# A change to a kernel

A Trainium2 kernel in Tile. Each change is traced through the code before it is run; then its result is given, and at the end why.

## The inputs

From the reference program:

~~~python
kernel_name = 'mk_adaln_attn_ffn_d1_seqx_r4_f3e687'
~~~

The reference program's inputs, by name, type and shape:

~~~text
x: float32 [4, 512, 512]
fside_BxSxS_0: float32 [4, 512, 512]
cond_512: float32 [4, 128]
L0_cond_w: float32 [512]
L0_cond_u: float32 [512]
L0_attn_Wq: float32 [512, 2048]
L0_attn_Wk: float32 [512, 2048]
L0_attn_Wv: float32 [512, 2048]
L0_attn_Wo: float32 [2048, 512]
L0_attn_betas: float32 [1, 16, 1, 128]
L0_cond2_w: float32 [512]
L0_cond2_u: float32 [512]
L0_ffn_W1: float32 [2048, 512]
L0_ffn_W2: float32 [512, 2048]
L0_ffn_W3: float32 [2048, 512]
~~~

## The kernel

This version passes the check below.

~~~python
import math
from contextlib import ExitStack, nullcontext
import concourse.bass as bass
import concourse.tile as tile
from concourse import mybir
from concourse._compat import with_exitstack
F32 = mybir.dt.float32
FR = mybir.dt.float32r
AF = mybir.ActivationFunctionType
ALU = mybir.AluOpType
AX = mybir.AxisListType
PSUM = bass.MemoryType.PSUM
DRAM = bass.MemoryType.DRAM
P = 128
NB, T, C = 4, 512, 512
NC = C // P
H = 16
NG = H // 2
NS = T // P
HID = 2048
DQ = 32
NH = HID // P
EXP30 = math.exp(30.0)
BIG = 3e38
EXP_LN_SET = 6
NJ = 16
NI = P // NJ
HB = 8
LATER = 150
GH = 2
STEP = 2
@with_exitstack
def tile_block(
    ctx: ExitStack,
    tc: tile.TileContext,
    xT: bass.AP,
    xB: bass.AP,
    fT: bass.AP,
    condT: bass.AP,
    cw: bass.AP,
    betas: bass.AP,
    wqk: bass.AP,
    wv: bass.AP,
    wo: bass.AP,
    w13: bass.AP,
    w2: bass.AP,
    had: bass.AP,
    eyes: bass.AP,
    mask: bass.AP,
    outT: bass.AP,
):
    nc = tc.nc
    V, S, G = nc.vector, nc.scalar, nc.gpsimd
    class Queue:
        fixed, last = False, None
        def put(self, r):
            if self.fixed and self.last is not None:
                tc.add_manual_dep(
                    r.ins,
                    self.last.name,
                    mybir.DependencyInfo(mybir.DependencyClass.NoSync, mybir.DependencyReason.DATA),
                    reason="order of the products",
                )
            self.last = r.ins
            return r
        def matmul(self, *a, **k):
            return self.put(nc.tensor.matmul(*a, **k))
        def transpose(self, *a, **k):
            return self.put(nc.tensor.transpose(*a, **k))
    PE = Queue()
    scale = 1.0 / math.sqrt(P)
    def dma(out, in_):
        return nc.sync.dma_start(out=out, in_=in_)
    class later:
        def __init__(self, n):
            self.n = n
        def __enter__(self):
            self.p = tc.cur_priority
            tc.cur_priority = self.p + self.n
        def __exit__(self, *a):
            tc.cur_priority = self.p
    S.add_instruction(
        mybir.InstLoadActFuncSet(
            name=nc.get_next_instruction_name(), engine=S.engine, ins=[], outs=[], act_func_set_id=EXP_LN_SET
        )
    )
    const = ctx.enter_context(tc.tile_pool(name="const", bufs=1))
    dram = ctx.enter_context(tc.tile_pool(name="park", bufs=1, space=DRAM))
    park2 = dram.tile([NB, P, NC, 2, NS, P // 2], F32, name="park2")
    parka = dram.tile([NB, P, NC, T], F32, name="parka")
    parkx = dram.tile([NB, P, NC, T], F32, name="parkx")
    parky = dram.tile([NB, P, NC, T], F32, name="parky")
    parkw = dram.tile([NH, P, C // DQ, DQ], F32, name="parkw")
    parkh = dram.tile([C // DQ, P, NH, DQ], F32, name="parkh")
    parkb = dram.tile([2, H * P], F32, name="parkb")
    condt = const.tile([P, NB], F32, name="condt")
    dma(condt, condT)
    cws = const.tile([P, 4, NC], F32, name="cws")
    dma(cws, cw)
    eye = const.tile([P, 2, P], F32, name="eye")
    ident, perm = eye[:, 0, :], eye[:, 1, :]
    masks = const.tile([P, P], F32, name="masks")
    mz0 = const.tile([P, P + 1], F32, name="mz0")
    V.memset(mz0[:, 0:P], 0.0)
    V.memset(mz0[:, P : P + 1], -1.0 / P)
    def sigmoid(out, in_):
        S.activation(out, in_, AF.Exp, scale=-1.0)
        V.tensor_scalar(out, out, 1.0, None, ALU.add)
        V.reciprocal(out, out)
    tf = const.tile([P, NB], F32, name="tf")
    cb = const.tile([P, NB], F32, name="cb")
    hb = const.tile([P, NB], F32, name="hb")
    dec = const.tile([P, 2, NB, NC], F32, name="dec")
    rest = const.tile([P, 2, NB, NC], F32, name="rest")
    with tc.tile_pool(name="ini", bufs=1) as ini, tc.tile_pool(
        name="inip", bufs=1, space=PSUM
    ) as inip:
        ones = ini.tile([P, P], F32, name="ones")
        V.memset(ones, 1.0)
        ps = inip.tile([P, NB], F32, name="ps_tf")
        PE.matmul(ps, ones, condt, start=True, stop=True)
        sigmoid(tf, ps)
        V.tensor_scalar(cb, tf, -0.2, -0.8, ALU.mult, ALU.add)
        V.tensor_scalar(hb, tf, 0.5, 0.5, ALU.mult, ALU.add)
        ew = ini.tile([P, 2, NC], F32, name="ew")
        S.activation(ew, cws[:, 0:2, :], AF.Exp)
        S.activation(ew, ew, AF.Exp, scale=-1.0)
        for i in range(2):
            for b in range(NB):
                V.tensor_scalar(dec[:, i, b, :], ew[:, i, :], hb[:, b : b + 1], None, ALU.mult)
        lo = ini.tile([P, 2, NB, NC], F32, name="lo")
        V.tensor_scalar(lo, dec, -1.0, 1.0, ALU.mult, ALU.add)
        V.scalar_tensor_tensor(rest, dec, 1.0, lo, ALU.add, ALU.mult)
    def split(hi, lo, src, eng_hi, eng_lo):
        if eng_hi is S:
            S.copy(hi, src)
        else:
            eng_hi.tensor_copy(hi, src)
        eng_lo.tensor_tensor(lo, src, hi.bitcast(F32), ALU.subtract)
    attn = ExitStack()
    apool = attn.enter_context(tc.tile_pool(name="acts", bufs=1))
    cpool = None
    def wkv(pool, b, c, which, done):
        dcol = dec[:, which, b, c : c + 1]
        d_bc = dcol.to_broadcast([P, T])
        kt = pool.tile([P, T], F32, name="kt")
        dma(kt, fT[b, :, c, :])
        e = pool.tile([P, T], F32, name="e")
        S.activation(e, kt, AF.Exp)
        eu = pool.tile([P, T], F32, name="eu")
        S.activation(eu, kt, AF.Exp, bias=cws[:, 2 + which, c : c + 1])
        V.tensor_scalar(e, e, EXP30, None, ALU.min)
        ev = pool.tile([P, T], F32, name="ev")
        G.tensor_tensor(ev, e, kt, ALU.mult)
        last = pool.tile([P, 2], F32, name="last")
        for n, x in enumerate((e, ev)):
            V.tensor_tensor_scan(x, d_bc, x, 0.0, ALU.mult, ALU.add)
            V.tensor_tensor(last[:, n : n + 1], x[:, T - 1 : T], dcol, ALU.mult)
            S.mul(x, x, rest[:, which, b, c : c + 1])
            V.tensor_tensor_scan(x[:, ::-1], d_bc, x[:, ::-1], last[:, n : n + 1], ALU.mult, ALU.add)
        if pool is cpool:
            mark = V.tensor_scalar(eu, eu, EXP30, None, ALU.min)
            G.tensor_tensor(e, e, eu, ALU.add)
            G.tensor_tensor(eu, eu, kt, ALU.mult)
        else:
            V.scalar_tensor_tensor(e, eu, EXP30, e, ALU.min, ALU.add)
            mark = V.scalar_tensor_tensor(eu, eu, EXP30, kt, ALU.min, ALU.mult)
        G.tensor_tensor(ev, ev, eu, ALU.add)
        done(ev, e, eu, kt)
        return mark.ins
    def ratio(num, den, y, b):
        S.activation(y, den, AF.Ln)
        S.activation(y, y, AF.Exp, scale=-1.0)
        G.tensor_tensor(den, den, y, ALU.mult)
        V.scalar_tensor_tensor(y, den, 2.0, y, ALU.subtract, ALU.mult)
        V.scalar_tensor_tensor(num, num, cb[:, b : b + 1], y, ALU.mult, ALU.mult)
    def cond1(pool, b, c, done):
        def fin(num, den, y, kt):
            xt = kt if pool is cpool else pool.tile([P, T], F32, name="xt")
            dma(xt, xT[b, :, c, :])
            S.activation(xt, xt, AF.Exp, scale=-1.0)
            G.tensor_scalar(xt, xt, 1.0, 1.0, ALU.add, ALU.mult)
            V.scalar_tensor_tensor(den, den, 1e-8, xt, ALU.max, ALU.mult)
            V.tensor_scalar(den, den, BIG, None, ALU.min)
            ratio(num, den, y, b)
            done(num)
        return wkv(pool, b, c, 0, fin)
    def cond2_pre(pool, b, c):
        def fin(num, den, y, kt):
            V.tensor_scalar(den, den, 1e-8, BIG, ALU.max, ALU.min)
            ratio(num, den, y, b)
            nv = num.rearrange("p (s half r) -> p s half r", s=NS, half=2)
            for half in range(2):
                dma(park2[b - b % 2 + half, :, c, b % 2], nv[:, :, half, :])
        return wkv(pool, b, c, 1, fin)
    def w2_products(pool, ps_pool, hads, q):
        raw = pool.tile([P, NH, DQ], F32, name="w2raw")
        dma(raw, w2[q])
        ps = ps_pool.tile([P, NH, DQ], F32, name="big")
        nc.tensor.matmul(ps, hads, raw, start=True, stop=True)
        a = pool.tile([P, NH, DQ], F32, name="w2out")
        S.mul(a, ps, 1.0 / math.sqrt(HID))
        dma(parkh[q], a)
    def w2_sums(q):
        a = cpool.tile([P, NH, DQ], F32, name="kt")
        dma(a, parkh[q])
        o = cpool.tile([P, NH, DQ], F32, name="ev")
        for st in range(4):
            s = 1 << st
            av = a.rearrange("p (n two s) d -> p n two (s d)", two=2, s=s)
            ov = o.rearrange("p (n two s) d -> p n two (s d)", two=2, s=s)
            G.tensor_tensor(ov[:, :, 0], av[:, :, 0], av[:, :, 1], ALU.add)
            G.tensor_tensor(ov[:, :, 1], av[:, :, 0], av[:, :, 1], ALU.subtract)
            a, o = o, a
        dma(parkw[:, :, q, :].rearrange("j p d -> p j d"), a)
    wp = attn.enter_context(tc.tile_pool(name="w", bufs=1))
    jp = attn.enter_context(tc.tile_pool(name="job", bufs=2))
    rp = attn.enter_context(tc.tile_pool(name="raw", bufs=1))
    def load_split(src, name, pool, bufs, eng):
        hi = pool.tile([P, 1024], FR, name=name + "hi", bufs=bufs)
        lo = pool.tile([P, 1024], FR, name=name + "lo", bufs=bufs)
        for i in range(4):
            cols = bass.ts(i, T // 2)
            raw = rp.tile([P, T // 2], F32, name="raw", bufs=4)
            dma(raw, src[:, cols])
            split(hi[:, cols], lo[:, cols], raw, eng, G)
        return hi, lo
    def load_group(g, eng=V, extra=None):
        ws = {}
        def more(bufs):
            return (extra, 1) if extra else (wp, bufs)
        def qk(i, pool, bufs):
            w = load_split(wqk[2 * g + i].rearrange("p a c k -> p (a c k)"), "qk", pool, bufs, eng)
            ws[f"qk{i}"] = [t.rearrange("p (a c k) -> p a c k", a=2, c=NC) for t in w]
        qk(0, wp, 3)
        w = load_split(wv[g].rearrange("p c k -> p (c k)"), "v", *more(1), eng)
        ws["v"] = [t.rearrange("p (c k) -> p c k", c=NC) for t in w]
        qk(1, *more(3))
        for i, n in enumerate(("nbe", "omb")):
            t = wp.tile([P, 2 * P], F32, name=n, bufs=2)
            dma(t, parkb[i : i + 1, 256 * g : 256 * g + 256].to_broadcast([P, 256]))
            ws[n] = t.rearrange("p (h v) -> p h v", h=2)
        return ws
    def three(ps, pairs, first=True, last=True):
        n = 3 * len(pairs)
        i = 0
        for (lh, ll), (rh, rl) in pairs:
            for l, r in ((lh, rh), (lh, rl), (ll, rh)):
                PE.matmul(ps, l, r, start=first and i == 0, stop=last and i == n - 1)
                i += 1
    def value_tiles(out):
        vt = jp.tile([P, NS, 2, P + 1], F32, name="vt")
        vs = jp.tile([P, NS, 2, P], F32, name="vs")
        out += [vt, vs]
        G.memset(vt[:, :, :, P : P + 1], -1.0)
        return vt, vs
    def keep_values(ws, tp, ps, vt, vs):
        S.copy(vt[:, 2 * tp : 2 * tp + 2, :, 0:P], ps)
        G.tensor_tensor(
            vs[:, 2 * tp : 2 * tp + 2],
            vt[:, 2 * tp : 2 * tp + 2, :, 0:P],
            ws["omb"][:, None, :, :].to_broadcast([P, 2, 2, P]),
            ALU.mult,
        )
    def keep_projection(which, ps, out):
        full = jp.tile([P, T], F32, name="qk"[which] + "T")
        S.copy(full, ps)
        part = slice(P, T) if which == 0 else slice(0, T - P)
        sg = jp.tile([P, T - P], F32, name="qk"[which] + "s", bufs=3)
        S.activation(sg, full[:, part], AF.Exp)
        V.tensor_scalar(sg, sg, 1.0, None, ALU.min)
        V.scalar_tensor_tensor(sg, full[:, part], 1.0, sg, ALU.add, ALU.max)
        out += [full, sg.rearrange("p (s t) -> p s t", t=P)]
    def first_job(pool, ws, ahi, alo, v, qk):
        vp = [pool.tile([P, 2, 2, P], F32, name=f"v{tp}") for tp in range(NS // 2)]
        qp = [[pool.tile([P, T], F32, name=f"qk{i}{which}") for which in range(2)] for i in range(2)]
        for c in range(NC):
            for tp in range(NS // 2):
                for i in range(2):
                    tsl = bass.ts(2 * tp + i, P)
                    three(
                        vp[tp][:, i].rearrange("p h v -> p (h v)"),
                        [((ahi[:, c, tsl], alo[:, c, tsl]), [w[:, c, :] for w in ws["v"]])],
                        first=c == i == 0,
                        last=c == NC - 1 and i == 1,
                    )
            for i in range(2):
                for which in (1, 0):
                    three(
                        qp[i][which],
                        [([w[:, which, c, :] for w in ws[f"qk{i}"]], (ahi[:, c, :], alo[:, c, :]))],
                        first=c == 0,
                        last=c == NC - 1,
                    )
        vt, vs = value_tiles(v)
        for i in range(2):
            for which in (1, 0):
                keep_projection(which, qp[i][which], qk[i])
        for tp in range(NS // 2):
            keep_values(ws, tp, vp[tp], vt, vs)
    def values(ws, ahi, alo, out):
        vt, vs = value_tiles(out)
        whi, wlo = ws["v"]
        for tp in range(NS // 2):
            ps = pbig.tile([P, 2, 2, P], F32, name="big")
            for i in range(2):
                tsl = bass.ts(2 * tp + i, P)
                for c in range(NC):
                    three(
                        ps[:, i].rearrange("p h v -> p (h v)"),
                        [((ahi[:, c, tsl], alo[:, c, tsl]), (whi[:, c, :], wlo[:, c, :]))],
                        first=c == 0,
                        last=c == NC - 1,
                    )
                    if (i, c) in ((0, 2), (1, 1)):
                        yield
            keep_values(ws, tp, ps, vt, vs)
            yield
    def project(ws, i, which, ahi, alo, out):
        whi, wlo = ws[f"qk{i}"]
        ps = pbig.tile([P, T], F32, name="big")
        for c in range(NC):
            for n, (l, r) in enumerate(((whi, ahi), (whi, alo), (wlo, ahi))):
                k = 3 * c + n
                PE.matmul(ps, l[:, which, c, :], r[:, c, :], start=k == 0, stop=k == 3 * NC - 1)
                if k in (3, 7):
                    yield
        keep_projection(which, ps, out)
        yield
    def attend(ws, i, vt, vs, kT, ks, qT, qs, ohi, olo):
        yield
        sc = psml.tile([P, NS, P], F32, name="sc")
        for s in range(NS):
            PE.matmul(sc[:, s, :], qT[:, bass.ts(s, P)], kT[:, bass.ts(s, P)], start=True, stop=True)
        pr = jp.tile([P, NS, P], F32, name="pr")
        V.tensor_tensor(pr, sc, masks[:, None, :].to_broadcast([P, NS, P]), ALU.add)
        mx = jp.tile([P, NS], F32, name="mx")
        V.reduce_max(mx, pr, axis=AX.X)
        V.tensor_scalar(mx, mx, -scale, None, ALU.mult)
        sm = jp.tile([P, NS], F32, name="sm")
        for s in range(NS):
            S.activation(
                pr[:, s, :], pr[:, s, :], AF.Exp, bias=mx[:, s : s + 1], scale=scale, accum_out=sm[:, s : s + 1]
            )
        V.reciprocal(sm, sm)
        G.tensor_tensor(pr, pr, sm[:, :, None].to_broadcast([P, NS, P]), ALU.mult)
        kn_ps = psml.tile([P, NS - 1, P], F32, name="tr")
        for s in range(NS - 1):
            PE.transpose(kn_ps[:, s, :], ks[:, s, :], ident)
        kn = jp.tile([P, NS - 1, P], F32, name="kn")
        S.copy(kn, kn_ps)
        yield
        mem = mz0
        ams = []
        for s in range(NS):
            if s > 0:
                n = 2 if s < NS - 1 else 1
                qk_ps = psml.tile([P, 2, P + 1], F32, name="qk")
                if n == 2:
                    PE.matmul(qk_ps[:, 1, :], ks[:, s, :], mem, start=True, stop=True)
                PE.matmul(qk_ps[:, 0, :], qs[:, s - 1, :], mem, start=True, stop=True)
                rd = jp.tile([P, 2], F32, name="rd")
                V.reciprocal(rd[:, 0:n], qk_ps[:, 0:n, P])
                if n == 2:
                    V.scalar_tensor_tensor(
                        vt[:, s, i, 0:P], qk_ps[:, 1, 0:P], rd[:, 1:2], vt[:, s, i, 0:P], ALU.mult, ALU.add
                    )
                am = jp.tile([P, P], F32, name="am", bufs=6)
                V.scalar_tensor_tensor(am, qk_ps[:, 0, 0:P], rd[:, 0:1], ws["nbe"][:, i, :], ALU.mult, ALU.mult)
                ams.append(am)
                yield
            if s < NS - 1:
                up = psml.tile([P, P + 1], F32, name="up")
                PE.matmul(up, kn[:, s, :], vt[:, s, i, :], start=True, stop=True)
                new = jp.tile([P, P + 1], F32, name="mem", bufs=3)
                V.tensor_tensor(new, up, mem, ALU.add)
                mem = new
                yield
            if s == 1:
                pt_ps = psml.tile([P, NS, P], F32, name="tr")
                for t in range(NS):
                    PE.matmul(pt_ps[:, t, :], pr[:, t, :], perm, is_transpose=True, start=True, stop=True)
                pt = jp.tile([P, NS, P], F32, name="pt", bufs=1)
                S.copy(pt, pt_ps)
        yield "out"
        at = psml.tile([P, NS, P], F32, name="at")
        for s in range(NS):
            PE.matmul(at[:, s, :], vs[:, s, i, :], pt[:, s, :], start=True, stop=s == 0)
            if s > 0:
                PE.matmul(at[:, s, :], ams[s - 1], perm, is_transpose=True, start=False, stop=True)
        av = at.rearrange("p s (j i) -> p j s i", j=NJ)
        S.copy(ohi, av)
        V.tensor_tensor(olo, av, ohi.bitcast(F32), ALU.subtract)
    def project_out(k, ohi, olo, lo=0, n=T):
        cols = slice(lo, lo + n)
        for c in range(NC):
            ps = pbig.tile([P, n], F32, name="big")
            for jq in range(4):
                raw = op.tile([P, 4, P], F32, name="wor", bufs=3)
                dma(raw, wo[c, jq])
                whi = op.tile([P, 4, P], FR, name="wohi", bufs=2)
                wlo = op.tile([P, 4, P], FR, name="wolo", bufs=2)
                split(whi, wlo, raw, V, V)
                for i in range(4):
                    j = 4 * jq + i
                    three(
                        ps,
                        [((whi[:, i, :], wlo[:, i, :]), (ohi[:, j, cols], olo[:, j, cols]))],
                        first=j == 0,
                        last=j == NJ - 1,
                    )
                    if n == T or i % 2:
                        yield
            for m in range(lo, lo + n, T // 2):
                part = slice(m, m + T // 2)
                xc = rp.tile([P, T // 2], F32, name="raw", bufs=4)
                dma(xc, xB[k, :, c, part])
                V.tensor_tensor(xc, xc, ps[:, m - lo : m - lo + T // 2], ALU.add)
                dma(parkx[k, :, c, part], xc)
                sg = rp.tile([P, T // 2], F32, name="raw", bufs=4)
                S.activation(sg, xc, AF.Exp, scale=-1.0)
                S.activation(sg, sg, AF.Ln, bias=1.0)
                gate = S.activation(sg, sg, AF.Exp, scale=-1.0)
                b2 = rp.tile([P, T // 2], F32, name="raw", bufs=4)
                dma(b2, park2[k, :, c].rearrange("p b s r -> p (b s r)")[:, part])
                V.tensor_tensor(b2, b2, sg, ALU.mult)
                sent = dma(parky[k, :, c, part], b2)
        return gate.ins, sent.ins
    def act_tiles():
        return (
            apool.tile([P, NC, T], FR, name="hi", bufs=2),
            apool.tile([P, NC, T], FR, name="lo", bufs=2),
        )
    acts = {}
    with (
        tc.tile_pool(name="startx", bufs=1) as sx,
        tc.tile_pool(name="start0", bufs=4) as s0,
        tc.tile_pool(name="startw", bufs=3) as sw,
        tc.tile_pool(name="w2p", bufs=2, space=PSUM) as w2p,
        tc.tile_pool(name="first", bufs=1, space=PSUM) as fps,
    ):
        def betas_and_masks():
            dma(eye, eyes)
            dma(masks, mask)
            row = sw.tile([16, P], F32, name="row", bufs=1)
            dma(row, betas)
            sg = sw.tile([16, P], F32, name="sg", bufs=1)
            sigmoid(sg, row)
            ng = sw.tile([16, P], F32, name="ng", bufs=1)
            om = sw.tile([16, P], F32, name="om", bufs=1)
            V.tensor_scalar(ng, sg, -1.0, None, ALU.mult)
            V.tensor_scalar(om, sg, -1.0, 1.0, ALU.mult, ALU.add)
            dma(parkb[0].rearrange("(h v) -> h v", v=P), ng)
            dma(parkb[1].rearrange("(h v) -> h v", v=P), om)
        for b in range(2):
            hi, lo = acts[b] = act_tiles()
            for c in range(NC):
                with tc.issue_after(mark) if b else nullcontext():
                    m = cond1(s0, b, c, lambda a: split(hi[:, c, :], lo[:, c, :], a, S, V))
                mark = mark if b else m
            if b == 0:
                betas_and_masks()
                weights = {0: load_group(0, S)}
                v1, qk1 = [], [[], []]
                first_job(fps, weights[0], hi, lo, v1, qk1)
                with later(LATER):
                    hads = sw.tile([P, P], F32, name="hads", bufs=1)
                    dma(hads, had)
                    for q in range(C // DQ):
                        w2_products(sw, w2p, hads, q)
                weights[1] = load_group(1, S, sx)
    pbig = attn.enter_context(tc.tile_pool(name="pbig", bufs=3, space=PSUM, reuse_waits="tile"))
    psml = attn.enter_context(tc.tile_pool(name="psml", bufs=1, space=PSUM, reuse_waits="tile"))
    op = attn.enter_context(tc.tile_pool(name="wo", bufs=1, reuse_waits="tile"))
    cpool = attn.enter_context(tc.tile_pool(name="cond", bufs=1))
    opool = attn.enter_context(tc.tile_pool(name="heads", bufs=1, reuse_waits="tile"))
    conds = [lambda b=b, c=c: cond2_pre(cpool, b, c) for b in range(2) for c in range(NC)]
    conds += [
        lambda b=b, c=c: cond1(cpool, b, c, lambda a: dma(parka[b, :, c, :], a)) for b in range(2, NB) for c in range(NC)
    ]
    conds += [lambda b=b, c=c: cond2_pre(cpool, b, c) for b in range(2, NB) for c in range(NC)]
    sums = [lambda q=q: w2_sums(q) for q in range(C // DQ)]
    pend = []
    for n in range(4):
        pend += conds[4 * n : 4 * n + 4] + sums[n : n + 1]
    for n in range(4):
        pend += sums[3 * n + 4 : 3 * n + 6] + conds[16 + 2 * n : 18 + 2 * n] + sums[3 * n + 6 : 3 * n + 7]
    chains = []
    def advance(stop=None):
        for ch in list(chains):
            ch["wait"] -= 1
            if ch["wait"] > 0 or (ch["part"][0] == stop and ch["at"] == "out"):
                continue
            try:
                ch["at"] = next(ch["gen"])
                ch["wait"] = STEP
            except StopIteration:
                chains.remove(ch)
    def run(gen, stop=None):
        for _ in gen:
            advance(stop)
    def flat(t):
        return t.rearrange("p j b s h i -> p j (b s h i)")
    waiting = None
    PE.fixed = True
    for pair in range(2):
        for half in range(2):
            k = 2 * pair + half
            ohi = opool.tile([P, NJ, 2, NS, HB, NI], FR, name="ohi")
            olo = opool.tile([P, NJ, 2, NS, HB, NI], FR, name="olo")
            jobs = [(gg, n) for gg in range(HB // 2) for n in range(2)]
            if k == 0:
                jobs[1:3] = jobs[2:0:-1]
            for gg, n in jobs:
                g = half * HB // 2 + gg
                ahi, alo = acts[2 * pair + n]
                if n == 1 and (pair, g) != (1, NG - 1) and (g + 1) % NG not in weights:
                    weights[(g + 1) % NG] = load_group((g + 1) % NG)
                ws = weights[g] if n == 0 else weights.pop(g)
                ready = k == gg == n == 0
                v = v1 if ready else []
                if not ready:
                    run(values(ws, ahi, alo, v))
                for i in range(2):
                    qk = qk1[i] if ready else []
                    if not ready:
                        run(project(ws, i, 1, ahi, alo, qk))
                        run(project(ws, i, 0, ahi, alo, qk))
                    o = (slice(None), slice(None), n, slice(None), 2 * gg + i, slice(None))
                    gen = attend(ws, i, *v, *qk, ohi[o], olo[o])
                    chains.append(dict(gen=gen, wait=STEP + 6 * (ready and i), at=None, part=(k, n)))
                    if pend and (k > 0 or gg > 1 or gg == n == 1):
                        with later(LATER):
                            pend.pop(0)()
                if waiting:
                    while any(ch["part"][0] < k for ch in chains):
                        advance(k)
                    run(project_out(*waiting), k)
                    waiting = None
                if pair == 0 and g == NG - 1:
                    hi, lo = acts[2 + n] = act_tiles()
                    for c in range(NC):
                        for cols in (slice(0, T // 2), slice(T // 2, T)):
                            a = rp.tile([P, T // 2], F32, name="raw", bufs=4)
                            dma(a, parka[2 + n, :, c, cols])
                            split(hi[:, c, cols], lo[:, c, cols], a, V, G)
            waiting = (k, flat(ohi), flat(olo))
    while any(ch["part"] == (3, 0) for ch in chains):
        advance()
    run(project_out(*waiting, 0, T // 2))
    while chains:
        advance()
    before = tc.cur_priority
    rest_of = project_out(*waiting, T // 2, T // 2)
    while True:
        try:
            next(rest_of)
        except StopIteration as e:
            gate, sent = e.value
            break
    PE.fixed = False
    attn.close()
    fp = ctx.enter_context(tc.tile_pool(name="ffn", bufs=2, reuse_waits="tile"))
    wf = ctx.enter_context(tc.tile_pool(name="wf", bufs=1, reuse_waits="tile"))
    xf = {
        n: ctx.enter_context(tc.tile_pool(name=n, bufs=1, reuse_waits="tile"))
        for n in ("a0", "a1", "y0", "a2", "a3", "y1", "y2", "y3")
    }
    po = ctx.enter_context(tc.tile_pool(name="po", bufs=4, space=PSUM, reuse_waits="tile"))
    pg = ctx.enter_context(tc.tile_pool(name="pg", bufs=2, space=PSUM, reuse_waits="tile"))
    pl = ctx.enter_context(tc.tile_pool(name="pl", bufs=2, space=PSUM, reuse_waits="tile"))
    x1, acts = {}, {}
    def block(b):
        hi = xf[f"a{b}"].tile([P, NC, T], FR, name="hi")
        lo = xf[f"a{b}"].tile([P, NC, T], FR, name="lo")
        x1[b] = xf[f"y{b}"].tile([P, NC, T], F32, name="y")
        for c in range(NC):
            b2 = fp.tile([P, T], F32, name="b2")
            dma(b2, parky[b, :, c, :])
            split(hi[:, c, :], lo[:, c, :], b2, V, G)
        acts[b] = (hi, lo)
    def ffn_weights(hc):
        raw = wf.tile([P, 2, NC, P], F32, name="raw13", bufs=2)
        dma(raw, w13[hc])
        h13 = wf.tile([P, 2, NC, P], FR, name="w13hi", bufs=4)
        l13 = wf.tile([P, 2, NC, P], FR, name="w13lo", bufs=4)
        split(h13, l13, raw, V, G)
        raw = wf.tile([P, NC, P], F32, name="raw2", bufs=2)
        dma(raw.rearrange("p q d -> p (q d)"), parkw[hc].rearrange("p q d -> p (q d)"))
        h2 = wf.tile([P, NC, P], FR, name="w2hi", bufs=4)
        l2 = wf.tile([P, NC, P], FR, name="w2lo", bufs=4)
        split(h2, l2, raw, V, G)
        return (h13, l13), (h2, l2)
    after = tc.cur_priority
    tc.cur_priority = before
    block(0)
    nxt = [ffn_weights(hc) for hc in range(GH)]
    block(1)
    block(2)
    tc.cur_priority = max(after, tc.cur_priority)
    block(3)
    with tc.issue_after(sent):
        for b in range(NB):
            dma(x1[b], parkx[b])
    for g in range(NH // GH):
        w13s, w2s = zip(*nxt)
        if g < NH // GH - 1:
            nxt = [ffn_weights((g + 1) * GH + k) for k in range(GH)]
        for b in range(NB):
            ahi, alo = acts[b]
            hid = []
            for k in range(GH):
                whi, wlo = w13s[k]
                gp = pg.tile([P, T], F32, name="gp")
                three(gp, [((whi[:, 0, c, :], wlo[:, 0, c, :]), (ahi[:, c, :], alo[:, c, :])) for c in range(NC)])
                lp = pl.tile([P, T], F32, name="lp")
                three(lp, [((whi[:, 1, c, :], wlo[:, 1, c, :]), (ahi[:, c, :], alo[:, c, :])) for c in range(NC)])
                gs = fp.tile([P, T], F32, name="gs")
                with tc.issue_after(gate) if g == 0 else nullcontext():
                    S.activation(gs, gp, AF.Silu)
                V.tensor_tensor(gs, gs, lp, ALU.mult)
                hi = fp.tile([P, T], FR, name="hhi", bufs=4)
                lo = fp.tile([P, T], FR, name="hlo", bufs=4)
                split(hi, lo, gs, S, G)
                hid.append((hi, lo))
            for c in range(NC):
                op = po.tile([P, T], F32, name="op")
                three(op, [((w2s[k][0][:, c, :], w2s[k][1][:, c, :]), hid[k]) for k in range(GH)])
                V.tensor_tensor(x1[b][:, c, :], x1[b][:, c, :], op, ALU.add)
                if g == NH // GH - 1:
                    dma(outT[b, :, c, :], x1[b][:, c, :])
def kernel(**inputs):
    import numpy as np
    import concourse.bacc as bacc
    from concourse.bass_utils import run_bass_kernel_spmd
    a = {k: np.asarray(v) for k, v in inputs.items()}
    def chan(x):
        return x.transpose(0, 2, 1).reshape(NB, NC, P, T).transpose(0, 2, 1, 3)
    def blocked(x):
        x = x.reshape(2, 2, P, NC, NS, 2, P // 2)
        return x.transpose(0, 5, 2, 3, 1, 4, 6).reshape(NB, P, NC, T)
    def unblocked(y):
        y = y.reshape(2, 2, P, NC, 2, NS, P // 2)
        return y.transpose(0, 4, 2, 3, 5, 1, 6).reshape(NB, P, NC, T)
    def per_head(w):
        return w.reshape(NC, P, H, P).transpose(2, 1, 0, 3)
    def rows(w):
        return w.reshape(NH, P, NC, P).transpose(0, 3, 2, 1)
    hh = np.array([[1.0]], np.float32)
    for _ in range(7):
        hh = np.block([[hh, hh], [hh, -hh]])
    eye = np.eye(P, dtype=np.float32)
    tri = np.where(np.tril(np.ones((P, P), bool)), 0.0, -1e30).astype(np.float32)
    cols = [a[n].reshape(NC, P).T for n in ("L0_cond_w", "L0_cond2_w", "L0_cond_u", "L0_cond2_u")]
    arrays = {
        "xT": chan(a["x"]),
        "xB": blocked(chan(a["x"])),
        "fT": chan(a["fside_BxSxS_0"]),
        "condT": a["cond_512"].T,
        "cw": np.stack(cols, axis=1),
        "betas": a["L0_attn_betas"].reshape(H, P),
        "wqk": np.stack([per_head(a["L0_attn_Wq"]), per_head(a["L0_attn_Wk"])], axis=2),
        "wv": a["L0_attn_Wv"].reshape(NC, P, NG, 2 * P).transpose(2, 1, 0, 3),
        "wo": a["L0_attn_Wo"].reshape(4, 4, P, NC, P).transpose(3, 0, 2, 1, 4),
        "w13": np.stack([rows(a["L0_ffn_W1"]), rows(a["L0_ffn_W3"])], axis=2),
        "w2": a["L0_ffn_W2"].reshape(C // DQ, DQ, NH, P).transpose(0, 3, 2, 1),
        "had": hh,
        "eyes": np.stack([eye, eye[:, np.arange(P).reshape(NI, NJ).T.reshape(-1)]], axis=1),
        "mask": tri,
    }
    arrays = {k: np.ascontiguousarray(v) for k, v in arrays.items()}
    nc = bacc.Bacc("TRN2", target_bir_lowering=False, num_devices=1, dynamic_dma_scratch_size=2048)
    args = {
        k: nc.dram_tensor(k, v.shape, mybir.dt.from_np(v.dtype), kind="ExternalInput").ap() for k, v in arrays.items()
    }
    args["outT"] = nc.dram_tensor("outT", (NB, P, NC, T), F32, kind="ExternalOutput").ap()
    with tile.TileContext(nc, schedule_with_timeline_sim=True) as tc:
        tile_block(tc, **args)
    r = run_bass_kernel_spmd(nc, [arrays], core_ids=[0])
    got = unblocked(np.asarray(r.results[0]["outT"]))
    return np.ascontiguousarray(got.transpose(0, 3, 2, 1).reshape(NB, T, C))
~~~

## The check

Each version is built for the chip and then run in the instruction-level simulator with its race detector on. The run must end, and the outputs must be finite and agree with the reference within bounds. A version can fail by a data race, a semaphore race, a deadlock, NaN or inf, wrong values, a read of memory that it has not written, or a refusal by the build. The simulator fills memory that was never written with NaN and refuses most reads of bytes that still belong to an earlier tile. Tile gives a tile its slot at its first write; tiles of one tag take their slots in the order in which the code first writes them, while other ready work may be reordered; a deadlock over slots is found when the kernel is built. The race detector takes semaphore waits and drains, with what follows from them, as order. Queue order serves between TensorE's matmuls and transposes, except in the row-tile case below; on another engine it does not order a compute instruction's write after an earlier compute instruction's read, whatever the distance. It also counts as data races, when nothing orders them, two engines on one PSUM bank and 32-partition quadrant, reads included; two matmuls from different row tiles of one tiling mode into one bank and quadrant; and two Pool instructions in which different Q7 cores both read or both write the same 16 partitions, the cores being counted from each operand's start partition. A wait on an engine's compute instruction covers its earlier compute instructions. Most reads of SBUF or PSUM bytes last written under another tensor's name are refused, padding included.

## Change 1, to the kernel above

~~~diff
--- before.py
+++ after.py
@@ -27,8 +27,9 @@
 NI = P // NJ
 HB = 8
 LATER = 150
+HOLD = 4
 GH = 2
-STEP = 2
+WAITS = (2,2,2,4,2,4,1,1,5,1)
 @with_exitstack
 def tile_block(
     ctx: ExitStack,
@@ -250,7 +251,7 @@
                 i += 1
     def value_tiles(out):
         vt = jp.tile([P, NS, 2, P + 1], F32, name="vt")
-        vs = jp.tile([P, NS, 2, P], F32, name="vs")
+        vs = jp.tile([P, NS, 2, P], F32, name="vs", bufs=3)
         out += [vt, vs]
         G.memset(vt[:, :, :, P : P + 1], -1.0)
         return vt, vs
@@ -298,24 +299,22 @@
                 keep_projection(which, qp[i][which], qk[i])
         for tp in range(NS // 2):
             keep_values(ws, tp, vp[tp], vt, vs)
-    def values(ws, ahi, alo, out):
-        vt, vs = value_tiles(out)
+    def values(ws, tp, ahi, alo, vt, vs):
         whi, wlo = ws["v"]
-        for tp in range(NS // 2):
-            ps = pbig.tile([P, 2, 2, P], F32, name="big")
-            for i in range(2):
-                tsl = bass.ts(2 * tp + i, P)
-                for c in range(NC):
-                    three(
-                        ps[:, i].rearrange("p h v -> p (h v)"),
-                        [((ahi[:, c, tsl], alo[:, c, tsl]), (whi[:, c, :], wlo[:, c, :]))],
-                        first=c == 0,
-                        last=c == NC - 1,
-                    )
-                    if (i, c) in ((0, 2), (1, 1)):
-                        yield
-            keep_values(ws, tp, ps, vt, vs)
-            yield
+        ps = pbig.tile([P, 2, 2, P], F32, name="big")
+        for i in range(2):
+            tsl = bass.ts(2 * tp + i, P)
+            for c in range(NC):
+                three(
+                    ps[:, i].rearrange("p h v -> p (h v)"),
+                    [((ahi[:, c, tsl], alo[:, c, tsl]), (whi[:, c, :], wlo[:, c, :]))],
+                    first=c == 0,
+                    last=c == NC - 1,
+                )
+                if (i, c) in ((0, 2), (1, 1)):
+                    yield
+        keep_values(ws, tp, ps, vt, vs)
+        yield
     def project(ws, i, which, ahi, alo, out):
         whi, wlo = ws[f"qk{i}"]
         ps = pbig.tile([P, T], F32, name="big")
@@ -328,7 +327,6 @@
         keep_projection(which, ps, out)
         yield
     def attend(ws, i, vt, vs, kT, ks, qT, qs, ohi, olo):
-        yield
         sc = psml.tile([P, NS, P], F32, name="sc")
         for s in range(NS):
             PE.matmul(sc[:, s, :], qT[:, bass.ts(s, P)], kT[:, bass.ts(s, P)], start=True, stop=True)
@@ -347,7 +345,7 @@
         kn_ps = psml.tile([P, NS - 1, P], F32, name="tr")
         for s in range(NS - 1):
             PE.transpose(kn_ps[:, s, :], ks[:, s, :], ident)
-        kn = jp.tile([P, NS - 1, P], F32, name="kn")
+        kn = jp.tile([P, NS - 1, P], F32, name="kn", bufs=3)
         S.copy(kn, kn_ps)
         yield
         mem = mz0
@@ -368,21 +366,21 @@
                 am = jp.tile([P, P], F32, name="am", bufs=6)
                 V.scalar_tensor_tensor(am, qk_ps[:, 0, 0:P], rd[:, 0:1], ws["nbe"][:, i, :], ALU.mult, ALU.mult)
                 ams.append(am)
-                yield
+                yield "out" if s == NS - 1 else None
             if s < NS - 1:
                 up = psml.tile([P, P + 1], F32, name="up")
                 PE.matmul(up, kn[:, s, :], vt[:, s, i, :], start=True, stop=True)
-                new = jp.tile([P, P + 1], F32, name="mem", bufs=3)
+                new = jp.tile([P, P + 1], F32, name="mem", bufs=4)
                 V.tensor_tensor(new, up, mem, ALU.add)
                 mem = new
                 yield
-            if s == 1:
+            if s == 2:
                 pt_ps = psml.tile([P, NS, P], F32, name="tr")
                 for t in range(NS):
                     PE.matmul(pt_ps[:, t, :], pr[:, t, :], perm, is_transpose=True, start=True, stop=True)
-                pt = jp.tile([P, NS, P], F32, name="pt", bufs=1)
+                pt = jp.tile([P, NS, P], F32, name="pt", bufs=2)
                 S.copy(pt, pt_ps)
-        yield "out"
+                yield
         at = psml.tile([P, NS, P], F32, name="at")
         for s in range(NS):
             PE.matmul(at[:, s, :], vs[:, s, i, :], pt[:, s, :], start=True, stop=s == 0)
@@ -487,18 +485,30 @@
         pend += sums[3 * n + 4 : 3 * n + 6] + conds[16 + 2 * n : 18 + 2 * n] + sums[3 * n + 6 : 3 * n + 7]
     chains = []
     def advance(stop=None):
+        held = 0
         for ch in list(chains):
             ch["wait"] -= 1
-            if ch["wait"] > 0 or (ch["part"][0] == stop and ch["at"] == "out"):
-                continue
-            try:
-                ch["at"] = next(ch["gen"])
-                ch["wait"] = STEP
-            except StopIteration:
-                chains.remove(ch)
+            if ch["part"][0] == stop and ch["at"] == "out":
+                ch["wait"] = max(ch["wait"], 1 + HOLD * held)
+                held += 1
+            elif ch["wait"] <= 0:
+                step(ch)
+    def step(ch):
+        try:
+            ch["at"] = next(ch["gen"])
+            ch["wait"] = WAITS[ch["n"]]
+            ch["n"] += 1
+        except StopIteration:
+            chains.remove(ch)
     def run(gen, stop=None):
         for _ in gen:
             advance(stop)
+    def products(gen):
+        nonlocal waiting
+        if waiting and all(ch["part"][0] > waiting[0] for ch in chains):
+            part, waiting = waiting, None
+            run(project_out(*part), part[0] + 1)
+        run(gen, waiting[0] + 1 if waiting else None)
     def flat(t):
         return t.rearrange("p j b s h i -> p j (b s h i)")
     waiting = None
@@ -520,23 +530,19 @@
                 ready = k == gg == n == 0
                 v = v1 if ready else []
                 if not ready:
-                    run(values(ws, ahi, alo, v))
+                    value_tiles(v)
                 for i in range(2):
                     qk = qk1[i] if ready else []
                     if not ready:
-                        run(project(ws, i, 1, ahi, alo, qk))
-                        run(project(ws, i, 0, ahi, alo, qk))
+                        products(values(ws, i, ahi, alo, *v))
+                        products(project(ws, i, 1, ahi, alo, qk))
+                        products(project(ws, i, 0, ahi, alo, qk))
                     o = (slice(None), slice(None), n, slice(None), 2 * gg + i, slice(None))
                     gen = attend(ws, i, *v, *qk, ohi[o], olo[o])
-                    chains.append(dict(gen=gen, wait=STEP + 6 * (ready and i), at=None, part=(k, n)))
+                    chains.append(dict(gen=gen, wait=WAITS[0] + 5 * (ready and i), n=1, at=None, part=(k, n)))
                     if pend and (k > 0 or gg > 1 or gg == n == 1):
                         with later(LATER):
                             pend.pop(0)()
-                if waiting:
-                    while any(ch["part"][0] < k for ch in chains):
-                        advance(k)
-                    run(project_out(*waiting), k)
-                    waiting = None
                 if pair == 0 and g == NG - 1:
                     hi, lo = acts[2 + n] = act_tiles()
                     for c in range(NC):
~~~

### Trace

1. The hunks in order.
 - Constants: `HOLD = 4` is added and `STEP` becomes `WAITS` (ten numbers).
 - `value_tiles`: tag `vs` goes to 3 slots.
 - `values` now does one `tp` per call, with the tiles passed in; its tag is `big` in `pbig` (3 banks).
 - `attend`: the first `yield` is gone; `kn` has 3 slots, `mem` 4, `pt` 2; the `pt` block moves to `s == 2` with a yield; "out" is yielded at `s == NS - 1`.
 - `advance`/`step`: per-chain waits, and held chains are staggered.
 - `products` is new and starts `project_out` once no old chain is left.
 - Main loop: the first chain is appended after `tp` 0 only, and the block `if waiting: while any(...)` with its drain is removed. This moves the accesses of `project_out` to tags `raw`, `big` and `wor`.

2. Space. Bytes per partition in the attention phase, small tiles padded to 32: const 2528, acts 32768, w 36864, raw 4096, job 56192 (vt 8256, vs 12288, qT and kT 8192, qs and ks 9216, pr 4096, kn 4608, am 3072, mem 2176, pt 4096, small ones 192), wo 14336, cond 8224, heads 65536. The sum is 220544. The Trainium skill gives 224 KiB active; less the 2048 of `dynamic_dma_scratch_size` that is 227328, so it fits. PSUM: `pbig` 3 banks plus sc, tr, qk, up, at makes 8.

3. Index of `WAITS`. `attend` now has steps: 1 softmax and `kn`; 2 `up` s=0; 3 `qk` s=1; 4 `up` s=1; 5 `qk` s=2; 6 `up` s=2; 7 `pt`; 8 `qk` s=3 ("out"); 9 `at`. Eight yields raise `n` from 1 to 9, so the last index read is 8. The waits are 2,2,2,4,2,4,1,1,5; step ages are 2, 4, 6, 10, 12, 16, 17, 18, 23. No index error.

4. Does a chain with i=0 read `vt[:, 2]` before `keep_values` of `tp` 1 writes it? The chain is appended, then `products(values(ws, 1, ...))` gives 3 advances, with `keep_values` traced before the third. Step 5 is at age 12, so the write comes first, unless `project_out` with its 64 yields runs ahead of that call. Where that runs is counted next.

5. When does `products` start `project_out`? Each head has values 3, project 3 and project 3, so 9 advances. At the end of a part, the last chain B (i=1) has just been appended with age 0, and `waiting` is set. In the next part, job (0,0) makes 18 advances, with checks at 0, 3, 6, 9, 12 and 15; B is present at each. Job (0,1), i=0: check at 18 (B there), at 21 (B there), then advances 22 to 24 in `project(ws, 0, 1, ...)`; B ends at 23. The check at 24, before `project(ws, 0, 0, ...)`, finds only chains of the new part. So `project_out` is traced there, in the middle of the second job. At that point the live chains C and D belong to job (0,0), whose `vt` is complete; the question of step 4 is closed by this count.

6. What else has moved relative to `project_out`? Formerly it ran inside job (0,0), before `n == 1`. Now it comes after the head of job (0,1), where `weights[(g + 1) % NG] = load_group((g + 1) % NG)` has been traced. For k=1, g=4 and `load_group(5)` is traced first. Both take `raw` slots: `raw = rp.tile([P, T // 2], F32, name="raw", bufs=4)` in `load_split`, and `xc`, `sg`, `b2` in `project_out`, all under tag "raw" of `rp`.

7. The `raw` order at k=1: four tiles for qk0 of group 5, four for v, four for qk1, then `xc` of `project_out` c=0. Tiles of one tag are first written in code order, so `xc` needs the v tiles to have passed through. A v raw is freed by its `split`, which writes `hi` of tag `vhi`; `*more(1)` gives one slot. That slot holds group 4's v. Its last reader is `values(ws, 1, ...)` of job (0,1), i=1, which is traced after `project_out`. The first qk load can take the third `qk` slot, but qk1 of group 5 needs qk0 of group 4 released, whose last reader is `project(ws, 0, 0, ...)` of this job, also after `project_out`.

8. Can PE run those readers before `project_out` ends? `PE.fixed = True`, and `put` adds a dependency of each product on the previous one, so no. Can `project_out` end without `xc`? It takes a `big` tile for each c: c=0, 1, 2 can occupy the three slots. The tile of c=0 is read only by `V.tensor_tensor(xc, xc, ps[...], ALU.add)`, whose `xc` comes from `dma(xc, xB[k, :, c, part])`, a first write waiting for a `raw` slot. So c=3 cannot get its bank.

9. The cycle: first product of `project_out` c=3 → release of `big` c=0 → `xc` → slots of `raw` → `split` of v of group 5 → release of v of group 4 → `values(ws, 1, ...)` in i=1 → (PE order) product of c=3. Could another order of ready work break it? The four v raws fill all four slots whatever the DMA order, and the tag order keeps `xc` behind them. Group 5's v cannot use the `extra` pool, since only `load_group(1, S, sx)` passes one. The cycle stands on every schedule.

10. Was this absent before? The removed block ran `project_out` in job (0,0), ahead of the `n == 1` load, so its raw tiles preceded the v tiles; the old `values` of the second job followed with no raw need between. That agrees with the earlier pass.

11. Remaining places. `value_tiles` writes the -1 column by `G.memset` before any reader. At k=0 the first two chains use the full `v1`. For `pt`, "tr" is taken by `kn_ps` and `pt_ps` of several chains in one traced order, each evacuated by `S.copy` at once, so nothing is held across yields. The release stagger `1 + HOLD * held` only delays chains; the final `advance()` calls pass `stop=None`, so all end.

12. Weighing: no read before write and no space fault was found, while step 9 gives a certain slot cycle at k=1. A cycle over slots is found when the kernel is built, before any value is computed. The forecast is a deadlock.

Verdict before the run: it deadlocks (chance of passing: 5 in 100).

### Result

The version deadlocked.

~~~text
DeadlockException: Deadlock detected!
Tile omb_4769 (needed by I-4770, InstDMACopy from kernel.py::74) is waiting for a slot of tag 'omb' (without tag= or offset=, a tile's tag is its name) of pool 'w' (bufs=2); all of that tag's slots are held by omb_2920, omb_3650.
Tile vhi_3612 (needed by I-3616, InstTensorCopy from kernel.py::139) is waiting for a slot of tag 'vhi' (without tag= or offset=, a tile's tag is its name) of pool 'w' (bufs=1); all of that tag's slots are held by vhi_2882.
Tile raw_3632 (needed by I-3633, InstDMACopy from kernel.py::74) is waiting for a slot of tag 'raw' (without tag= or offset=, a tile's tag is its name) of pool 'raw' (bufs=4); all of that tag's slots are held by raw_3614, raw_3618, raw_3622, raw_3626.
Tile nbe_4767 (needed by I-4768, InstDMACopy from kernel.py::74) is waiting for a slot of tag 'nbe' (without tag= or offset=, a tile's tag is its name) of pool 'w' (bufs=2); all of that tag's slots are held by nbe_2918, nbe_3648.
Tile vt_4771 (needed by I-4773, InstMemset from kernel.py::256) is waiting for a slot of tag 'vt' (without tag= or offset=, a tile's tag is its name) of pool 'job' (bufs=2); all of that tag's slots are held by vt_3652, vt_4397.
Tile big_4095 (needed by I-4102, InstMatmult from kernel.py::68) is waiting for a slot of tag 'big' (without tag= or offset=, a tile's tag is its name) of pool 'pbig' (bufs=3); all of that tag's slots are held by big_3758, big_3901, big_3998.
Tile wohi_4134 (needed by I-4136, InstTensorCopy from kernel.py::139) is waiting for a slot of tag 'wohi' (without tag= or offset=, a tile's tag is its name) of pool 'wo' (bufs=2); all of that tag's slots are held by wohi_4098, wohi_4116.
Tile wor_7108 (needed by I-7109, InstDMACopy from kernel.py::74) is waiting for a slot of tag 'wor' (without tag= or offset=, a tile's tag is its name) of pool 'wo' (bufs=3); all of that tag's slots are held by wor_4132, wor_4150, wor_7069.
[cut]
~~~

## Trying a fix

Steps 7 to 9 found it. `big_4095` is the bank of c=3, held off by `big_3758`, `big_3901`, `big_3998`. `raw_3632` is behind group 5's v tiles, and `vhi_3612` needs the slot of `vhi_2882`. Tracing the load at i == 1 puts `project_out`'s raw tiles first.

~~~diff
--- before.py
+++ after.py
@@ -525,6 +525,4 @@
                 g = half * HB // 2 + gg
                 ahi, alo = acts[2 * pair + n]
-                if n == 1 and (pair, g) != (1, NG - 1) and (g + 1) % NG not in weights:
-                    weights[(g + 1) % NG] = load_group((g + 1) % NG)
                 ws = weights[g] if n == 0 else weights.pop(g)
                 ready = k == gg == n == 0
@@ -533,4 +531,6 @@
                     value_tiles(v)
                 for i in range(2):
+                    if i == n == 1 and (pair, g) != (1, NG - 1) and (g + 1) % NG not in weights:
+                        weights[(g + 1) % NG] = load_group((g + 1) % NG)
                     qk = qk1[i] if ready else []
                     if not ready:
~~~

`project_out` starts at check 24, in i=0 of job (0,1), so its raw tiles now precede the next group's load in each part. That load waits only for `values(ws, 1, ...)`, which no longer has `project_out` ahead of it in need of those raws. Space stays at 220544 bytes and no slot count changes. The remaining risk is a second cycle hidden at k=0, where three chains overlap on `pr` and `am`; counting their ages found none. Chance of passing: 84 in 100.

The patched version passed the check.

The pass confirms that tracing the load at `i == n == 1` removes the cycle with every slot count kept; the patched version was not run on a chip. For the check it cures the fault. It gives up tracing the load before the job's first products. "waits only for `values(ws, 1, ...)`" is false: `qk1` of the next group also needs this group's `qk0` released. A separate tag for the raw tiles of `project_out` is another place, untested.

## Why change 1 failed

The rule is first write in code order among tiles of one tag, a stated builder rule; the other half is `PE.fixed = True`, with which `put` chains every product behind the previous one. Before the change, the block `if waiting: while any(...)` ran `project_out` in job (0,0), before the load at `n == 1`, so its raw tiles came ahead of that load's.

On a chip. The build stops while the instructions are being ordered, so no program exists and nothing reaches a chip.

The trace in hindsight. The forecast was right. Steps 5 to 9 decided it: the count of 24 advances, the raw order, and the cycle. The message confirms the slot links. The printed part does not show `xc` or the TensorE order; those two links come from the code. The space sum recounts to 220544 of 227328, and the `WAITS` ages 2, 4, 6, 10, 12, 16, 17, 18, 23 hold. The result settles that the chains did not break the cycle. It does not settle the other doubts (`vt` order, `pt`, `tr`) by itself, since the build stopped. The patched version passed with those lines kept.

To carry over. When a generator is moved so that its code now follows a weight load, list the tiles of each shared tag in code order and check whether the load's slots are freed only by products that the fixed TensorE order puts after the generator, and whether one of the generator's own products waits, here through a `big` bank, for a tile of that tag. Where both hold, the slots can form a cycle.
